# Two-phase macaron block (MoE feed-forward, banded relative-position attention, MoE feed-forward) with hand-written semaphores and per-engine loops over the batch

A Trainium2 kernel in raw Bass, reviewed for correctness before it was run.

## The reference

~~~python
import numpy as np
import jax
import jax.numpy as jnp
def _softmax(x, axis=-1):
    return jax.nn.softmax(x, axis=axis)
def _gelu(x):
    return jax.nn.gelu(x, approximate=True)
def _silu(x):
    return jax.nn.silu(x)
def _sigmoid(x):
    return jax.nn.sigmoid(x)
def _layernorm(x, axis=-1, eps=1e-05):
    m = jnp.mean(x, axis=axis, keepdims=True)
    v = jnp.var(x, axis=axis, keepdims=True)
    return (x - m) / jnp.sqrt(v + eps)
def _scatter_add(tgt, idx, src, axis=0):
    return tgt.at[idx].add(src)
def _segment_sum(src, seg, n):
    return jax.ops.segment_sum(src, seg, n)
kernel_name = 'mk_macaron_d1_jaxref_r8_444efa'
def setup_inputs(seed: int=0):
    np.random.seed(seed)
    _w = jnp.asarray
    def _L0_attn_setup():
        import jax, jax.numpy as jnp
        import numpy as np
        B, N, D = (1, 256, 128)
        H = 16
        HD = D // H
        MAX_REL = 100
        NUM_EMB = 2 * MAX_REL - 1
        NEG = 100000000.0
        def _rel_pos_logits(q_pos, rel_emb):
            L = q_pos.shape[0]
            pad_len = max(L - MAX_REL, 0)
            start = max(MAX_REL - L, 0)
            padded = jnp.pad(rel_emb, ((0, 0), (pad_len, pad_len), (0, 0)))
            used = padded[:, start:start + 2 * L - 1, :]
            q4 = q_pos.reshape(L, -1, H, HD)
            logits = jnp.einsum('lbhd,hmd->lbhm', q4, used)
            logits = logits.reshape(L, -1, 2 * L - 1)
            if pad_len > 0:
                logits = logits.at[:, :, :pad_len].add(-NEG)
                logits = logits.at[:, :, -pad_len:].add(-NEG)
            bh = logits.shape[1]
            x = jnp.pad(logits, ((0, 0), (0, 0), (0, 1)))
            x = jnp.transpose(x, (1, 0, 2)).reshape(bh, L * 2 * L)
            x = jnp.pad(x, ((0, 0), (0, L - 1)))
            x = x.reshape(bh, L + 1, 2 * L - 1)
            return x[:, :L, L - 1:]
        key = jax.random.key(seed)
        ks = jax.random.split(key, 6)
        x = jax.random.normal(ks[0], (B, N, D), dtype=jnp.float32)
        qkv_w = jax.random.normal(ks[1], (3 * D, D), dtype=jnp.float32) * 0.02
        qkv_b = jnp.zeros((3 * D,), dtype=jnp.float32)
        proj_w = jax.random.normal(ks[2], (D, D), dtype=jnp.float32) * 0.02
        proj_b = jnp.zeros((D,), dtype=jnp.float32)
        rel_emb = jax.random.normal(ks[3], (H, NUM_EMB, HD), dtype=jnp.float32) * HD ** (-0.5)
        return {'x': x, 'qkv_w': qkv_w, 'qkv_b': qkv_b, 'proj_w': proj_w, 'proj_b': proj_b, 'rel_emb': rel_emb}
    _L0_attn_in = _L0_attn_setup()
    def _L0_ffn_setup():
        import jax, jax.numpy as jnp
        import numpy as np
        DIM = 128
        HIDDEN = 512
        E = 8
        K = 2
        def _ffn_hidden(h, multiple_of=32):
            h = int(2 * h / 3)
            return multiple_of * ((h + multiple_of - 1) // multiple_of)
        EXP_HID = _ffn_hidden(HIDDEN)
        SH_HID = _ffn_hidden(HIDDEN // 2)
        def _swiglu(t, a, b, c):
            return jax.nn.silu(t @ a) * (t @ c) @ b
        key = jax.random.key(seed)
        ks = jax.random.split(key, 8)
        def xavier(k, shape, fan_in, fan_out):
            lim = np.sqrt(6.0 / (fan_in + fan_out)).astype(np.float32)
            return jax.random.uniform(k, shape, jnp.float32, -lim, lim)
        return {'x': jax.random.normal(ks[0], (2, 256, DIM), jnp.float32), 'gate_w': xavier(ks[1], (E, DIM), DIM, E), 'w1': xavier(ks[2], (E, DIM, EXP_HID), DIM, EXP_HID), 'w2': xavier(ks[3], (E, EXP_HID, DIM), EXP_HID, DIM), 'w3': xavier(ks[4], (E, DIM, EXP_HID), DIM, EXP_HID), 'sw1': xavier(ks[5], (DIM, SH_HID), DIM, SH_HID), 'sw2': xavier(ks[6], (SH_HID, DIM), SH_HID, DIM), 'sw3': xavier(ks[7], (DIM, SH_HID), DIM, SH_HID)}
    _L0_ffn_in = _L0_ffn_setup()
    _d = {'L0_attn_x': _L0_attn_in['x'], 'L0_attn_qkv_w': _L0_attn_in['qkv_w'], 'L0_attn_qkv_b': _L0_attn_in['qkv_b'], 'L0_attn_proj_w': _L0_attn_in['proj_w'], 'L0_attn_proj_b': _L0_attn_in['proj_b'], 'L0_attn_rel_emb': _L0_attn_in['rel_emb'], 'L0_ffn_gate_w': _L0_ffn_in['gate_w'], 'L0_ffn_w1': _L0_ffn_in['w1'], 'L0_ffn_w2': _L0_ffn_in['w2'], 'L0_ffn_w3': _L0_ffn_in['w3'], 'L0_ffn_sw1': _L0_ffn_in['sw1'], 'L0_ffn_sw2': _L0_ffn_in['sw2'], 'L0_ffn_sw3': _L0_ffn_in['sw3']}
    _x0 = _d['L0_attn_x']
    _d['L0_attn_x'] = jax.random.normal(jax.random.fold_in(jax.random.key(seed), 1), (4, 512, 128), dtype=_x0.dtype)
    del _x0
    return _d
def reference(L0_attn_x, L0_attn_qkv_w, L0_attn_qkv_b, L0_attn_proj_w, L0_attn_proj_b, L0_attn_rel_emb, L0_ffn_gate_w, L0_ffn_w1, L0_ffn_w2, L0_ffn_w3, L0_ffn_sw1, L0_ffn_sw2, L0_ffn_sw3):
    def _L0_attn_ref(x, qkv_w, qkv_b, proj_w, proj_b, rel_emb):
        import jax, jax.numpy as jnp
        import numpy as np
        B, N, D = (1, 256, 128)
        H = 16
        HD = D // H
        MAX_REL = 100
        NUM_EMB = 2 * MAX_REL - 1
        NEG = 100000000.0
        def _rel_pos_logits(q_pos, rel_emb):
            L = q_pos.shape[0]
            pad_len = max(L - MAX_REL, 0)
            start = max(MAX_REL - L, 0)
            padded = jnp.pad(rel_emb, ((0, 0), (pad_len, pad_len), (0, 0)))
            used = padded[:, start:start + 2 * L - 1, :]
            q4 = q_pos.reshape(L, -1, H, HD)
            logits = jnp.einsum('lbhd,hmd->lbhm', q4, used)
            logits = logits.reshape(L, -1, 2 * L - 1)
            if pad_len > 0:
                logits = logits.at[:, :, :pad_len].add(-NEG)
                logits = logits.at[:, :, -pad_len:].add(-NEG)
            bh = logits.shape[1]
            x = jnp.pad(logits, ((0, 0), (0, 0), (0, 1)))
            x = jnp.transpose(x, (1, 0, 2)).reshape(bh, L * 2 * L)
            x = jnp.pad(x, ((0, 0), (0, L - 1)))
            x = x.reshape(bh, L + 1, 2 * L - 1)
            return x[:, :L, L - 1:]
        b, n, d = x.shape
        qkv = x @ qkv_w.T + qkv_b
        qkv = qkv.reshape(b, n, 3, H, HD).transpose(2, 0, 3, 1, 4)
        q, k, v = (qkv[0], qkv[1], qkv[2])
        scale = 1.0 / np.sqrt(HD).astype(np.float32)
        logits = jnp.einsum('bhqd,bhkd->bhqk', q, k) * scale
        q_pos = jnp.transpose(q, (0, 2, 1, 3)).reshape(n, b * H, HD)
        pos = _rel_pos_logits(q_pos, rel_emb).reshape(b, H, n, n)
        probs = jax.nn.softmax(logits + pos, axis=-1)
        out = jnp.einsum('bhqk,bhkd->bhqd', probs, v)
        out = jnp.transpose(out, (0, 2, 1, 3)).reshape(b, n, d)
        return out @ proj_w.T + proj_b
    def _L0_ffn_ref(x, gate_w, w1, w2, w3, sw1, sw2, sw3):
        import jax, jax.numpy as jnp
        import numpy as np
        DIM = 128
        HIDDEN = 512
        E = 8
        K = 2
        def _ffn_hidden(h, multiple_of=32):
            h = int(2 * h / 3)
            return multiple_of * ((h + multiple_of - 1) // multiple_of)
        EXP_HID = _ffn_hidden(HIDDEN)
        SH_HID = _ffn_hidden(HIDDEN // 2)
        def _swiglu(t, a, b, c):
            return jax.nn.silu(t @ a) * (t @ c) @ b
        B, S, D = x.shape
        xt = x.reshape(-1, D)
        T = xt.shape[0]
        logits = xt @ gate_w.T
        scores = jax.nn.softmax(logits, axis=-1)
        topk_w, topk_i = jax.lax.top_k(scores, K)
        comb = jnp.zeros((T, E), x.dtype).at[jnp.arange(T)[:, None], topk_i].add(topk_w)
        y = jnp.zeros_like(xt)
        for e in range(E):
            y = y + comb[:, e:e + 1] * _swiglu(xt, w1[e], w2[e], w3[e])
        y = y.reshape(B, S, D)
        return y + _swiglu(x, sw1, sw2, sw3)
    x = L0_attn_x
    x = x + 0.5 * _L0_ffn_ref(_layernorm(x, axis=-1), L0_ffn_gate_w, L0_ffn_w1, L0_ffn_w2, L0_ffn_w3, L0_ffn_sw1, L0_ffn_sw2, L0_ffn_sw3)
    x = x + _L0_attn_ref(_layernorm(x, axis=-1), L0_attn_qkv_w, L0_attn_qkv_b, L0_attn_proj_w, L0_attn_proj_b, L0_attn_rel_emb)
    x = x + 0.5 * _L0_ffn_ref(_layernorm(x, axis=-1), L0_ffn_gate_w, L0_ffn_w1, L0_ffn_w2, L0_ffn_w3, L0_ffn_sw1, L0_ffn_sw2, L0_ffn_sw3)
    return x
_drawn_inputs = setup_inputs
def setup_inputs(seed=0):
    import zlib
    import numpy as np
    out = dict(_drawn_inputs(seed))
    spreads = {'L0_attn_qkv_b': (0.0, 0.316), 'L0_attn_proj_b': (0.0, 0.1)}
    factors = {'L0_attn_qkv_w': 8.0, 'L0_attn_rel_emb': 8.0}
    for name, (base, spread) in spreads.items():
        noise = np.random.default_rng([zlib.crc32(name.encode()), seed]).standard_normal(out[name].shape)
        drawn = base * np.exp(spread * noise) if base else spread * noise
        out[name] = jnp.asarray(drawn.astype(out[name].dtype))
    for name, factor in factors.items():
        out[name] = (out[name] * factor).astype(out[name].dtype)
    return out
~~~

## The kernel

A first version; none has passed the check yet.

The kernel computes the whole block on one core in two loops over the four batches. The first loop runs the first feed-forward half-step, projects q, k and v, and writes relative-position logits to DRAM in a skewed layout that also carries out the reference's batch/position reshuffle. The second loop reloads q, k and v, runs attention on a 328-column band around each query tile, and finishes with the second feed-forward half-step. Weights, x and the double-buffered work tiles stay in SBUF, and the cross-engine waits inside the loops are on counted semaphores whose targets are computed from the loop turn.

~~~python
from contextlib import ExitStack
import concourse.bass as bass
from concourse import mybir
ALU = mybir.AluOpType
ACT = mybir.ActivationFunctionType
AX = mybir.AxisListType.X
F32 = mybir.dt.float32
F32R = mybir.dt.float32r
BF16 = mybir.dt.bfloat16
P = 128
B, N, D = 4, 512, 128
NT = N // P
E, EH, SH = 8, 352, 192
EPS = 1e-5
H, HD = 16, 8
NJ = H // 4
REACH = 99
NREL = 2 * REACH + 1
RW = NREL + 1
WIN = P + 2 * (REACH + 1)
OFF = P - (REACH + 1)
NEG = -1e8
QW = 232
QL = 32
QP = QL + NREL + QL + 1
ROW = H * QP
QS = P * (ROW + 1)
SCALE = float(1.0 / (8.0 ** 0.5))
def chunks(width):
    return [(c, min(P, width - c)) for c in range(0, width, P)]
EC, SC = chunks(EH), chunks(SH)
XC = [SC] + [EC] * E
UNITS = [(x, c) for x in range(E + 1) for c in range(len(XC[x]))]
NU = len(UNITS)
QT_CHUNKS = [[t for t in (qt - 1, qt, qt + 1) if 0 <= t < NT] for qt in range(NT)]
def head_steps():
    steps = []
    for n in range(NT * H + H):
        if n < NT * H:
            steps += [("dot", n), ("score", n)]
        if 0 <= n - 2 < NT * H:
            steps += [("turn", n - 2), ("exp", n - 2)]
        m = n - 3
        if 0 <= m < NT * H:
            steps.append(("pv", m))
            if m % H == H - 1:
                steps.append(("norm", m // H))
        if m >= H and m % H == 1:
            steps.append(("oT", m // H - 1))
        if m >= H and m % H == 3:
            steps += [("proj", m // H - 1), ("add", m // H - 1)]
    return steps
STEPS = head_steps()
TURNED = [s for s in STEPS if s[0] in ("turn", "oT", "proj")]
def slot(kind, n):
    return 4 + TURNED.index((kind, n)) % 3
class Count:
    def __init__(self, sem, *pers):
        self.sem, self.pers = sem, pers
    def wait_before(self, eng, b):
        k, turn = b
        eng.wait_ge(self.sem, turn * self.pers[k] + B * sum(self.pers[:k]))
    def wait(self, eng, b, n):
        k, turn = b
        eng.wait_ge(self.sem, turn * self.pers[k] + (B * sum(self.pers[:k]) + n))
def macaron_kernel(nc, x_d, gate_d, w1_d, w2_d, w3_d, sw1_d, sw2_d, sw3_d, wq_d, wk_d, wv_d, bq_d, bk_d, bv_d,
                   wp_d, bp_d, rel_d, ident_d, part_d, tri_d, out_d, scratch, qk_d, v_d):
    with ExitStack() as ctx:
        def sb(name, shape, dt=F32):
            return ctx.enter_context(nc.sbuf_tensor(name, shape, dt))
        def count(name, *pers):
            return Count(ctx.enter_context(nc.semaphore(name)), *pers)
        def sem(name):
            return ctx.enter_context(nc.semaphore(name))
        bank = ctx.enter_context(nc.psum_tensor("bank", [P, 8, 512], F32))
        w1 = sb("w1", [P, E, EH]); w3 = sb("w3", [P, E, EH]); w2 = sb("w2", [P, E, len(EC), D])
        sw1 = sb("sw1", [P, SH]); sw3 = sb("sw3", [P, SH]); sw2 = sb("sw2", [P, len(SC), D])
        gate = sb("gate", [P, E])
        wq = sb("wq", [P, NJ, P]); wk = sb("wk", [P, NJ, P]); wv = sb("wv", [P, D]); wp = sb("wp", [P, D])
        bq = sb("bq", [P, NJ]); bk = sb("bk", [P, NJ]); bks = sb("bks", [P, NJ]); bv = sb("bv", [P, D]); bp = sb("bp", [P, D])
        part = sb("part", [P, 6])
        rel = sb("rel", [P, NJ, RW]); rel_hi = sb("rel_hi", [P, NJ, RW], F32R); relr = sb("relr", [P, NJ, RW], F32R)
        ident = sb("ident", [P, P]); ident_b = sb("ident_b", [P, P], BF16); ones_b = sb("ones_b", [P, P], BF16)
        tri = sb("tri", [P, E, E])
        mhalf = sb("mhalf", [P, NT])
        x = sb("x", [P, B * NT, D])
        stats = sb("stats", [P, NT, 6]); mv = sb("mv", [P, NT, 2]); ve = sb("ve", [P, NT]); rstd = sb("rstd", [P, NT])
        xn = sb("xn", [P, NT, D]); xnT = sb("xnT", [P, N])
        gmax = sb("gmax", [P, NT]); gl = sb("gl", [P, NT, E]); gp = sb("gp", [P, NT, E]); gsum = sb("gsum", [P, NT])
        ginv = sb("ginv", [P, NT]); above = sb("above", [P, NT, E, E]); level = sb("level", [P, NT, E, E])
        rank = sb("rank", [P, NT, E]); comb = sb("comb", [P, NT, E])
        th = sb("th", [P, 2, N]); hs = sb("hs", [P, 2, N]); gT = sb("gT", [P, 2, len(EC), N]); acc = sb("acc", [P, NT, D])
        hi = sb("hi", [P, 2, N], F32R); lo = sb("lo", [P, 2, N])
        qk = sb("qk", [P, 2 * NJ, N], F32R); v = sb("v", [P, NT, H, HD + 1])
        rl = sb("rl", [P, 2, 4, 2, QP])
        skew = sb("skew", [P, 2, H, WIN])
        sc = sb("sc", [P, 3, 3 * P]); smax = sb("smax", [P, 4]); shift = sb("shift", [P, 2, P], BF16)
        pT = sb("pT", [P, 2, 3 * P])
        orec = sb("orec", [P, H]); on = sb("on", [P, 2, H, HD]); onT = sb("onT", [P, 2, P]); xb = sb("xb", [P, NT, D])
        s_w = sem("s_w"); s_wffn = sem("s_wffn"); s_x = sem("s_x"); s_cst = sem("s_cst"); s_rel = sem("s_rel")
        paced = sem("paced")
        s_stats = count("s_stats", 2 * NT, NT); s_mv = count("s_mv", 2 * NT, NT); s_ve = count("s_ve", 2, 1)
        s_rstd = count("s_rstd", 2, 1); s_xn = count("s_xn", 2, 1); s_tr = count("s_tr", 2, 1); s_xnT = count("s_xnT", 2, 1)
        s_gate = count("s_gate", 1, 1); s_gl = count("s_gl", 2, 2); s_gp = count("s_gp", 1, 1); s_gv = count("s_gv", 8, 8)
        s_comb = count("s_comb", 1, 1)
        s_h = count("s_h", NU, NU); s_th = count("s_th", NU, NU); s_hs = count("s_hs", NU, NU); s_g = count("s_g", NU, NU)
        s_y = count("s_y", E + 1, E + 1); s_acc = count("s_acc", E + 1, E + 1)
        s_v = count("s_v", 1); s_vb = count("s_vb", 1)
        s_p = count("s_p", 2 * NJ); s_hi = count("s_hi", 2 * NJ); s_lo = count("s_lo", 2 * NJ); s_qk = count("s_qk", 2 * NJ)
        NR = 2 * NJ
        s_r = count("s_r", NR); s_rl = [count(f"s_rl{i}", NR // 2) for i in range(2)]
        s_rw = [count(f"s_rw{i}", 32 * NR // 2, 0) for i in range(2)]
        s_qkvw = count("s_qkvw", 32, 0)
        s_tile = [count(f"s_tile{i}", 0, 32) for i in range(NT)]
        s_sk = [count(f"s_sk{i}", 0, 64 * NT // 2) for i in range(2)]
        NH = NT * H
        s_s = count("s_s", 0, NH); s_sc = count("s_sc", 0, NH); s_shift = count("s_shift", 0, NH); s_t = count("s_t", 0, NH)
        s_pT = count("s_pT", 0, NH); s_pv = count("s_pv", 0, NH); s_orec = count("s_orec", 0, NT); s_on = count("s_on", 0, NT)
        s_xb = count("s_xb", 0, NT); s_ot = count("s_ot", 0, NT); s_onT = count("s_onT", 0, NT); s_y2 = count("s_y2", 0, NT)
        s_x2 = count("s_x2", 0, NT); s_out = sem("s_out")
        block = ctx.enter_context(nc.Block())
        def hold(eng):
            eng.sem_inc(paced, 1)
        def xt(b, t):
            return x[:, bass.ds(b[1] * NT + t, 1), :].rearrange("p a d -> p (a d)")
        def scores_window(qt):
            return (REACH + 1 if qt == 0 else 0), (WIN - (REACH + 1) if qt == NT - 1 else WIN)
        @block.sync
        def _(sp):
            sp.dma_start(x[:], x_d.rearrange("b (t p) d -> p (b t) d", p=P)).then_inc(s_x, 16)
            for dst, src in ((ident, ident_d), (gate, gate_d), (tri, tri_d)):
                sp.dma_start(dst[:], src).then_inc(s_w, 16)
            sp.dma_start(sw1[:], sw1_d).then_inc(s_wffn, 16)
            sp.dma_start(sw3[:], sw3_d).then_inc(s_wffn, 16)
            for c, (r, m) in enumerate(SC):
                sp.dma_start(sw2[0:m, c, :], sw2_d[r:r + m, :]).then_inc(s_wffn, 16)
            sp.dma_start(w1[:], w1_d.rearrange("e d h -> d e h")).then_inc(s_wffn, 16)
            sp.dma_start(w3[:], w3_d.rearrange("e d h -> d e h")).then_inc(s_wffn, 16)
            for c, (r, m) in enumerate(EC):
                sp.dma_start(w2[0:m, :, c, :], w2_d[:, r:r + m, :].rearrange("e p d -> p e d")).then_inc(s_wffn, 16)
            for dst, src in ((wq, wq_d), (wk, wk_d), (wv, wv_d), (wp, wp_d), (bq, bq_d), (bk, bk_d), (bv, bv_d), (bp, bp_d),
                             (part, part_d), (rel, rel_d)):
                sp.dma_start(dst[:], src).then_inc(s_w, 16)
            with sp.Fori(0, B) as turn:
                b = (0, turn)
                s_vb.wait(sp, b, 1)
                hold(sp)
                s_qk.wait(sp, b, 2 * NJ)
                hold(sp)
                sp.dma_start(qk_d[bass.ds(turn, 1)].rearrange("a p f -> (a p) f"),
                             qk[:].bitcast(F32).rearrange("p j n -> p (j n)")).then_inc(s_qkvw.sem, 16)
                sp.dma_start(v_d[bass.ds(turn, 1)].rearrange("a p f -> (a p) f"),
                             v[:].rearrange("p t h d -> p (t h d)")).then_inc(s_qkvw.sem, 16)
                for n in range(NR):
                    pair, j = divmod(n, NJ)
                    s_rl[n % 2].wait(sp, b, n // 2 + 1)
                    hold(sp)
                    for i in range(2):
                        dst = bass.AP(scratch.tensor, scratch.offset + turn * QS + ((2 * pair + i) * NT * QS + 4 * j * QP),
                                      [[ROW + 1, P], [QP, 4], [1, QP - 1]])
                        sp.dma_start(dst, rl[:, n % 2, :, i, 0:QP - 1]).then_inc(s_rw[n % 2].sem, 16)
            for i in range(2):
                sp.wait_ge(s_rw[i].sem, B * s_rw[i].pers[0])
            sp.wait_ge(s_qkvw.sem, B * 32)
            with sp.Fori(0, B) as turn:
                b = (1, turn)
                def load_tile(turn, t):
                    sp.dma_start(qk[:, :, t * P:(t + 1) * P].bitcast(F32),
                                 qk_d[bass.ds(turn, 1)].rearrange("a p (j n) -> (a p) j n", n=N)[:, :, t * P:(t + 1) * P])\
                        .then_inc(s_tile[t].sem, 16)
                    sp.dma_start(v[:, t].rearrange("p h d -> p (h d)"),
                                 v_d[bass.ds(turn, 1)].rearrange("a p (t f) -> (a p) t f", t=NT)[:, t, :])\
                        .then_inc(s_tile[t].sem, 16)
                s_tr.wait_before(sp, b)
                hold(sp)
                for qt in range(NT):
                    if qt == 0:
                        for t in range(NT):
                            load_tile(turn, t)
                    if qt >= 2:
                        s_sc.wait(sp, b, (qt - 1) * H)
                        hold(sp)
                    for a in range(4):
                        src = bass.AP(scratch.tensor, scratch.offset + turn * (NT * QS) + (qt * QS + 32 * a * (ROW + 1) + QL - 1),
                                      [[ROW, 32], [QP, H], [1, QW]])
                        sp.dma_start(skew[32 * a:32 * a + 32, qt % 2, :, 32 * a:32 * a + QW], src).then_inc(s_sk[qt % 2].sem, 16)
            sp.wait_ge(s_out, 16 * B)
        @block.gpsimd
        def _(pool):
            nc.gpsimd.memset(skew[:], NEG).then_inc(s_cst, 1)
            nc.gpsimd.memset(rl[:], NEG).then_inc(s_cst, 1)
            nc.gpsimd.memset(mhalf[:], -0.5).then_inc(s_cst, 1)
            nc.gpsimd.memset(ones_b[:], 1.0).then_inc(s_cst, 1)
            nc.gpsimd.memset(v[:], 1.0).then_inc(s_cst, 1)
            nc.gpsimd.memset(sc[:], NEG).then_inc(s_cst, 1)
            pool.wait_ge(s_w, 16 * 13)
            nc.gpsimd.tensor_copy(ident_b[:], ident[:]).then_inc(s_cst, 1)
            pool.wait_ge(s_cst, 7)
            def rsqrt(b, l):
                s_ve.wait(pool, b, l + 1)
                nc.gpsimd.tensor_tensor(rstd[:], ve[:], mhalf[:], ALU.pow).then_inc(s_rstd.sem, 1)
            with pool.Fori(0, B) as turn:
                b = (0, turn)
                rsqrt(b, 0)
                rsqrt(b, 1)
            with pool.Fori(0, B) as turn:
                b = (1, turn)
                for n in range(NH):
                    s_sc.wait(pool, b, n + 1)
                    hold(pool)
                    if n >= 2:
                        s_t.wait(pool, b, n - 1)
                        hold(pool)
                    nc.gpsimd.tensor_scalar(shift[:, n % 2, :], ident[:], smax[:, n % 4:n % 4 + 1], -1.0,
                                            ALU.mult, ALU.mult).then_inc(s_shift.sem, 1)
                rsqrt(b, 0)
        @block.vector
        def _(dve):
            dve.wait_ge(s_w, 16 * 13)
            dve.wait_ge(s_x, 16)
            nc.vector.tensor_copy(rel_hi[:], rel[:]).then_inc(s_rel, 1)
            nc.vector.tensor_scalar(bks[:], bk[:], SCALE, None, ALU.mult).then_inc(s_rel, 1)
            dve.wait_ge(s_rel, 1)
            fl = "p j r -> p (j r)"
            nc.vector.tensor_scalar(rel[:], rel[:], part[:, 4:5], None, ALU.mult).then_inc(s_rel, 1)
            dve.wait_ge(s_rel, 3)
            nc.vector.scalar_tensor_tensor(relr[:].rearrange(fl), rel_hi[:].bitcast(F32).rearrange(fl), part[:, 3:4],
                                           rel[:].rearrange(fl), ALU.mult, ALU.add).then_inc(s_rel, 1)
            dve.wait_ge(s_cst, 7)
            def layernorm(b, l):
                if l == 1:
                    s_acc.wait(dve, b, E + 1)
                    hold(dve)
                if b[0] == 1:
                    s_x2.wait(dve, b, NT)
                    hold(dve)
                for t in range(NT):
                    nc.vector.bn_stats(stats[:, t, :], xt(b, t)).then_inc(s_stats.sem, 1)
                s_stats.wait(dve, b, l * NT + NT)
                hold(dve)
                for t in range(NT):
                    nc.vector.bn_aggr(mv[:, t, :], stats[:, t, :]).then_inc(s_mv.sem, 1)
                s_mv.wait(dve, b, l * NT + NT)
                nc.vector.tensor_scalar(ve[:], mv[:, :, 1], EPS, None, ALU.add).then_inc(s_ve.sem, 1)
                s_rstd.wait(dve, b, l + 1)
                hold(dve)
                for t in range(NT):
                    ins = nc.vector.tensor_scalar(xn[:, t, :], xt(b, t), mv[:, t, 0:1],
                                                  rstd[:, t:t + 1], ALU.subtract, ALU.mult)
                ins.then_inc(s_xn.sem, 1)
            def gating(b):
                def step(ins, n):
                    ins.then_inc(s_gv.sem, 1)
                    s_gv.wait(dve, b, n)
                logits = bank[:, 7, 0:NT * E].rearrange("p (t e) -> p t e", e=E)
                s_gate.wait(dve, b, 1)
                nc.vector.tensor_reduce(gmax[:], logits, AX, ALU.max).then_inc(s_gl.sem, 1)
                s_gl.wait(dve, b, 1)
                nc.vector.tensor_tensor(gl[:], logits, gmax[:].unsqueeze(2).broadcast_to([P, NT, E]),
                                        ALU.subtract).then_inc(s_gl.sem, 1)
                s_gp.wait(dve, b, 1)
                other = gp[:].unsqueeze(2).broadcast_to([P, NT, E, E])
                own = gp[:].unsqueeze(3).broadcast_to([P, NT, E, E])
                step(nc.vector.tensor_tensor(above[:], other, own, ALU.is_gt), 1)
                step(nc.vector.tensor_tensor(level[:], other, own, ALU.is_ge), 2)
                step(nc.vector.tensor_tensor(level[:], level[:], tri[:].unsqueeze(1).broadcast_to([P, NT, E, E]),
                                             ALU.mult), 3)
                step(nc.vector.tensor_tensor(above[:], above[:], level[:], ALU.max), 4)
                nc.vector.tensor_reduce(rank[:], above[:], AX, ALU.add).then_inc(s_gv.sem, 1)
                nc.vector.tensor_reduce(gsum[:], gp[:], AX, ALU.add).then_inc(s_gv.sem, 1)
                s_gv.wait(dve, b, 6)
                nc.vector.reciprocal(ginv[:], gsum[:]).then_inc(s_gv.sem, 1)
                nc.vector.scalar_tensor_tensor(comb[:], rank[:], 1.5, gp[:], ALU.is_lt, ALU.mult).then_inc(s_gv.sem, 1)
                s_gv.wait(dve, b, 8)
                nc.vector.scalar_tensor_tensor(comb[:], comb[:], 0.25, ginv[:].unsqueeze(2).broadcast_to([P, NT, E]),
                                               ALU.mult, ALU.mult).then_inc(s_comb.sem, 1)
            def hidden(b, u):
                xi, c = UNITS[u]
                m = XC[xi][c][1]
                n = u
                s_th.wait(dve, b, n + 1)
                nc.vector.scalar_tensor_tensor(hs[0:m, u % 2, :], th[0:m, u % 2, :], 1.0, bank[0:m, u % 2, :],
                                               ALU.add, ALU.mult).then_inc(s_hs.sem, 1)
                s_hs.wait(dve, b, n + 1)
                nc.vector.tensor_tensor(gT[0:m, xi % 2, c, :], hs[0:m, u % 2, :], bank[0:m, 2 + u % 2, :],
                                        ALU.mult).then_inc(s_g.sem, 1)
            def gather(b, xi):
                n = xi
                s_y.wait(dve, b, n + 1)
                hold(dve)
                if xi == 1:
                    s_comb.wait(dve, b, 1)
                    hold(dve)
                if xi:
                    s_acc.wait(dve, b, n)
                    hold(dve)
                for t in range(NT):
                    w = comb[:, t, xi - 1:xi] if xi else 0.25
                    before = acc[:, t, :] if xi else xt(b, t)
                    after = acc[:, t, :] if xi < E else xt(b, t)
                    ins = nc.vector.scalar_tensor_tensor(after, bank[:, 4 + xi % 2, t * D:(t + 1) * D], w, before,
                                                         ALU.mult, ALU.add)
                ins.then_inc(s_acc.sem, 1)
            def ffn(b):
                layernorm(b, 0)
                gating(b)
                u = 0
                for xi in range(E + 1):
                    for c in range(len(XC[xi])):
                        hidden(b, u)
                        u += 1
                    if xi:
                        gather(b, xi - 1)
                gather(b, E)
            def split(b, i):
                wide = bank[:, 4 + i % 2, :]
                bias = (bq if i < NJ else bk)[:, i % NJ:i % NJ + 1]
                s_hi.wait(dve, b, i + 1)
                whole = part[:, 2:3] if i < NJ else part[:, 5:6]
                nc.vector.tensor_scalar(lo[:, i % 2, :], wide, bias, whole, ALU.add, ALU.mult).then_inc(s_lo.sem, 1)
                s_lo.wait(dve, b, i + 1)
                keep = part[:, 0:1] if i < NJ else part[:, 3:4]
                nc.vector.scalar_tensor_tensor(qk[:, i, :], hi[:, i % 2, :].bitcast(F32), keep, lo[:, i % 2, :], ALU.mult, ALU.add).then_inc(s_qk.sem, 1)
            def relative(b, n):
                s_r.wait(dve, b, n + 1)
                if n >= 2:
                    s_rw[n % 2].wait(dve, b, 32 * (n // 2))
                src = bank[:, 4 * (n % 2):4 * (n % 2) + 4, 0:2 * RW].rearrange("p g (t r) -> p g t r", t=2)[:, :, :, 0:NREL]
                nc.vector.tensor_copy(rl[:, n % 2, :, :, QL:QL + NREL], src).then_inc(s_rl[n % 2].sem, 1)
            def scores(b, n):
                qt, h = divmod(n, H)
                lo_c, hi_c = scores_window(qt)
                s_s.wait(dve, b, n + 1)
                hold(dve)
                if h == 0:
                    s_sk[qt % 2].wait(dve, b, 64 * (qt // 2 + 1))
                    hold(dve)
                if n >= 3:
                    s_t.wait(dve, b, n - 2)
                    hold(dve)
                nc.vector.tensor_tensor_reduce(sc[:, n % 3, OFF + lo_c:OFF + hi_c], bank[:, n % 4, lo_c:hi_c],
                                               skew[:, qt % 2, h, lo_c:hi_c], 1.0, -3e38, ALU.add, ALU.max,
                                               smax[:, n % 4:n % 4 + 1]).then_inc(s_sc.sem, 1)
            def normalize(b, qt):
                o = bank[:, 7, 0:H * (HD + 1)].rearrange("p (h d) -> p h d", h=H)
                s_pv.wait(dve, b, (qt + 1) * H)
                nc.vector.reciprocal(orec[:], o[:, :, HD]).then_inc(s_orec.sem, 1)
                s_orec.wait(dve, b, qt + 1)
                nc.vector.tensor_tensor(on[:, qt % 2], o[:, :, 0:HD], orec[:].unsqueeze(2).broadcast_to([P, H, HD]),
                                        ALU.mult).then_inc(s_on.sem, 1)
            def project(b, qt):
                s_y2.wait(dve, b, qt + 1)
                hold(dve)
                nc.vector.tensor_tensor(xt(b, qt), bank[:, slot("proj", qt), 0:D],
                                        xb[:, qt, :], ALU.add).then_inc(s_x2.sem, 1)
            with dve.Fori(0, B) as turn:
                b = (0, turn)
                ffn(b)
                layernorm(b, 1)
                s_v.wait(dve, b, 1)
                nc.vector.tensor_tensor(v[:, :, :, 0:HD],
                                        bank[:, 7, :].rearrange("p (t h d) -> p t h d", t=NT, h=H),
                                        bv[:].rearrange("p (h d) -> p h d", h=H).unsqueeze(1).broadcast_to([P, NT, H, HD]),
                                        ALU.add).then_inc(s_vb.sem, 1)
                for i in range(2 * NJ):
                    split(b, i)
                for n in range(0, NR, 2):
                    relative(b, n)
                s_qkvw.wait(dve, b, 32)
                hold(dve)
            with dve.Fori(0, B) as turn:
                b = (1, turn)
                for t in range(NT):
                    nc.vector.tensor_tensor(xb[:, t, :], xt(b, t), bp[:], ALU.add).then_inc(s_xb.sem, 1)
                s_xb.wait(dve, b, NT)
                hold(dve)
                for kind, n in STEPS:
                    if kind == "score":
                        scores(b, n)
                    if kind == "norm":
                        normalize(b, n)
                    if kind == "add":
                        project(b, n)
                ffn(b)
        @block.scalar
        def _(act):
            act.wait_ge(s_w, 16 * 13)
            act.wait_ge(s_rel, 2)
            def flip(b, l):
                s_tr.wait(act, b, l + 1)
                nc.scalar.copy(xnT[:], bank[:, 6, :]).then_inc(s_xnT.sem, 1)
            def ffn(b):
                flip(b, 0)
                s_gl.wait(act, b, 2)
                nc.scalar.activation(gp[:], gl[:], ACT.Exp).then_inc(s_gp.sem, 1)
                for u, (xi, c) in enumerate(UNITS):
                    m = XC[xi][c][1]
                    n = u
                    s_h.wait(act, b, n + 1)
                    if u >= 2:
                        s_hs.wait(act, b, n - 1)
                    nc.scalar.activation(th[0:m, u % 2, :], bank[0:m, u % 2, :], ACT.Tanh, scale=0.5).then_inc(s_th.sem, 1)
            with act.Fori(0, B) as turn:
                b = (0, turn)
                ffn(b)
                flip(b, 1)
                for i in range(2 * NJ):
                    s_p.wait(act, b, i + 1)
                    if i >= 2:
                        s_qk.wait(act, b, i - 1)
                    if i < NJ:
                        nc.scalar.activation(hi[:, i % 2, :], bank[:, 4 + i % 2, :], ACT.Identity,
                                             bias=bq[:, i % NJ:i % NJ + 1]).then_inc(s_hi.sem, 1)
                    else:
                        nc.scalar.activation(hi[:, i % 2, :], bank[:, 4 + i % 2, :], ACT.Identity, scale=SCALE,
                                             bias=bks[:, i % NJ:i % NJ + 1]).then_inc(s_hi.sem, 1)
                for n in range(1, NR, 2):
                    s_r.wait(act, b, n + 1)
                    if n >= 2:
                        s_rw[n % 2].wait(act, b, 32 * (n // 2))
                    src = bank[:, 4 * (n % 2):4 * (n % 2) + 4, 0:2 * RW].rearrange("p g (t r) -> p g t r", t=2)[:, :, :, 0:NREL]
                    nc.scalar.copy(rl[:, n % 2, :, :, QL:QL + NREL], src).then_inc(s_rl[n % 2].sem, 1)
            with act.Fori(0, B) as turn:
                b = (1, turn)
                for kind, n in STEPS:
                    if kind == "exp":
                        qt = n // H
                        w = len(QT_CHUNKS[qt]) * P
                        s_t.wait(act, b, n + 1)
                        if n >= 2:
                            s_pv.wait(act, b, n - 1)
                        nc.scalar.activation(pT[:, n % 2, 0:w], bank[:, slot("turn", n), 0:w], ACT.Exp).then_inc(s_pT.sem, 1)
                    if kind == "oT":
                        s_ot.wait(act, b, n + 1)
                        if n >= 2:
                            s_y2.wait(act, b, n - 1)
                        nc.scalar.copy(onT[:, n % 2, :], bank[:, slot("oT", n), 0:P]).then_inc(s_onT.sem, 1)
                ffn(b)
                s_acc.wait(act, b, E + 1)
                hold(act)
                act.dma_start(out_d[bass.ds(turn, 1)].rearrange("a (t p) d -> p (a t) d", p=P),
                             x[:, bass.ds(turn * NT, NT), :]).then_inc(s_out, 16)
        @block.tensor
        def _(pe):
            pe.wait_ge(s_cst, 7)
            pe.wait_ge(s_rel, 4)
            pe.wait_ge(s_w, 16 * 13)
            pe.wait_ge(s_wffn, 16 * (4 + 2 + 3))
            mm = nc.tensor.matmul
            def flip(b, l):
                s_xn.wait(pe, b, l + 1)
                for t in range(NT):
                    ins = nc.tensor.transpose(bank[:, 6, t * P:(t + 1) * P], xn[:, t, :], ident[:])
                ins.then_inc(s_tr.sem, 1)
                s_xnT.wait(pe, b, l + 1)
            def up(b, u):
                xi, c = UNITS[u]
                r, m = XC[xi][c]
                if u >= 2:
                    s_g.wait(pe, b, u - 1)
                a, g3 = (w1[:, xi - 1, r:r + m], w3[:, xi - 1, r:r + m]) if xi else (sw1[:, r:r + m], sw3[:, r:r + m])
                mm(bank[0:m, u % 2, :], a, xnT[:], start=True, stop=True)
                mm(bank[0:m, 2 + u % 2, :], g3, xnT[:], start=True, stop=True).then_inc(s_h.sem, 1)
            def down(b, xi):
                n = xi
                last = sum(len(XC[i]) for i in range(xi + 1))
                s_g.wait(pe, b, last)
                if xi >= 2:
                    s_acc.wait(pe, b, n - 1)
                for t in range(NT):
                    for c, (r, m) in enumerate(XC[xi]):
                        w = w2[0:m, xi - 1, c, :] if xi else sw2[0:m, c, :]
                        ins = mm(bank[:, 4 + xi % 2, t * D:(t + 1) * D], gT[0:m, xi % 2, c, t * P:(t + 1) * P], w,
                                 start=(c == 0), stop=(c == len(XC[xi]) - 1))
                ins.then_inc(s_y.sem, 1)
            def ffn(b):
                flip(b, 0)
                for t in range(NT):
                    ins = mm(bank[:, 7, t * E:(t + 1) * E], xnT[:, t * P:(t + 1) * P], gate[:], start=True, stop=True)
                ins.then_inc(s_gate.sem, 1)
                u = 0
                for xi in range(E + 1):
                    for c in range(len(XC[xi])):
                        up(b, u)
                        u += 1
                    if xi:
                        down(b, xi - 1)
                down(b, E)
            with pe.Fori(0, B) as turn:
                b = (0, turn)
                ffn(b)
                flip(b, 1)
                for t in range(NT):
                    ins = mm(bank[:, 7, t * D:(t + 1) * D], xnT[:, t * P:(t + 1) * P], wv[:], start=True, stop=True)
                ins.then_inc(s_v.sem, 1)
                for i in range(2 * NJ):
                    if i >= 2:
                        s_lo.wait(pe, b, i - 1)
                    w = (wq if i < NJ else wk)[:, i % NJ, :]
                    mm(bank[:, 4 + i % 2, :], w, xnT[:], start=True, stop=True).then_inc(s_p.sem, 1)
                for n in range(NR):
                    pair, j = divmod(n, NJ)
                    if n == 0:
                        s_qk.wait(pe, b, 2 * NJ)
                    if n == 1:
                        s_vb.wait(pe, b, 1)
                    if n >= 2:
                        s_rl[n % 2].wait(pe, b, n // 2)
                    for i in range(2):
                        for g in range(4):
                            r = slice(32 * g, 32 * g + 32)
                            q4 = qk[r, j, 2 * pair + i:N:4]
                            ins = mm(bank[:, 4 * (n % 2) + g, i * RW:(i + 1) * RW], q4, relr[r, j, :], start=True, stop=True)
                    ins.then_inc(s_r.sem, 1)
                for i in range(2):
                    s_rl[i].wait(pe, b, NR // 2)
                    hold(pe)
            with pe.Fori(0, B) as turn:
                b = (1, turn)
                def free_slot(kind, n):
                    i = TURNED.index((kind, n))
                    if i >= 3:
                        was, m = TURNED[i - 3]
                        {"turn": s_pT, "oT": s_onT, "proj": s_x2}[was].wait(pe, b, m + 1)
                for kind, n in STEPS:
                    qt, h = divmod(n, H)
                    if kind == "dot":
                        j, g = divmod(h, 4)
                        r = slice(32 * g, 32 * g + 32)
                        lo_c, hi_c = scores_window(qt)
                        k0 = qt * P - (REACH + 1)
                        if n >= 4:
                            s_sc.wait(pe, b, n - 3)
                        if h == 0:
                            for t in QT_CHUNKS[qt]:
                                s_tile[t].wait(pe, b, 32)
                                hold(pe)
                        ins = mm(bank[:, n % 4, lo_c:hi_c], qk[r, j, qt * P:(qt + 1) * P], qk[r, NJ + j, k0 + lo_c:k0 + hi_c],
                                 start=True, stop=True)
                        ins.then_inc(s_s.sem, 1)
                    if kind == "turn":
                        tiles = QT_CHUNKS[qt]
                        first = tiles[0] - qt + 1
                        out = bank[:, slot("turn", n), 0:len(tiles) * P]
                        free_slot("turn", n)
                        s_shift.wait(pe, b, n + 1)
                        mm(out.rearrange("p (c q) -> p c q", q=P), ones_b[:],
                           shift[:, n % 2, :].unsqueeze(1).broadcast_to([P, len(tiles), P]), start=True, stop=False)
                        for i in range(len(tiles)):
                            ins = mm(out[:, i * P:(i + 1) * P], sc[:, n % 3, (first + i) * P:(first + i + 1) * P], ident[:],
                                     start=False, stop=(i == len(tiles) - 1), is_transpose=True)
                        ins.then_inc(s_t.sem, 1)
                    if kind == "pv":
                        if h == 0 and qt:
                            s_on.wait(pe, b, qt)
                        s_pT.wait(pe, b, n + 1)
                        tiles = QT_CHUNKS[qt]
                        for i, kt in enumerate(tiles):
                            ins = mm(bank[:, 7, h * (HD + 1):(h + 1) * (HD + 1)], pT[:, n % 2, i * P:(i + 1) * P], v[:, kt, h, :],
                                     start=(i == 0), stop=(i == len(tiles) - 1))
                        ins.then_inc(s_pv.sem, 1)
                    if kind == "oT":
                        s_on.wait(pe, b, n + 1)
                        free_slot("oT", n)
                        nc.tensor.transpose(bank[:, slot("oT", n), 0:P], on[:, n % 2].rearrange("p h d -> p (h d)"),
                                            ident[:]).then_inc(s_ot.sem, 1)
                    if kind == "proj":
                        s_onT.wait(pe, b, n + 1)
                        free_slot("proj", n)
                        mm(bank[:, slot("proj", n), 0:D], onT[:, n % 2, :], wp[:], start=True,
                           stop=True).then_inc(s_y2.sem, 1)
                s_x2.wait(pe, b, NT)
                ffn(b)
_OUTS = [((B, N, D), "float32")]
def kernel(**inputs):
    import numpy as _np
    import concourse.bacc as _bacc
    from concourse import mybir as _mybir
    from concourse.bass_utils import run_bass_kernel_spmd as _run
    a = {k.replace("L0_", ""): _np.asarray(v) for k, v in inputs.items()}
    def copies(w):
        w = w.reshape(NJ, 4, 1, HD, -1)
        return _np.broadcast_to(w, (NJ, 4, 4, HD, w.shape[-1])).reshape(NJ, P, -1)
    wqkv, bqkv = a["attn_qkv_w"].reshape(3, D, D), a["attn_qkv_b"].reshape(3, D)
    rel = _np.zeros((H, HD, RW), _np.float32)
    rel[:, :, :NREL] = a["attn_rel_emb"].transpose(0, 2, 1)
    part = _np.zeros((4, 4, HD, 6), _np.float32)
    for c in range(4):
        for at, low in ((0, c % 2), (3, c // 2)):
            part[:, c, :, at] = -1.0 if low else 1.0
            part[:, c, :, 2 if at == 0 else 4] = 1.0 if low else 0.0
        part[:, c, :, 5] = SCALE * (c // 2)
    arrays = {
        "x": a["attn_x"], "gate": a["ffn_gate_w"].T, "w1": a["ffn_w1"], "w2": a["ffn_w2"], "w3": a["ffn_w3"],
        "sw1": a["ffn_sw1"], "sw2": a["ffn_sw2"], "sw3": a["ffn_sw3"],
        "wq": copies(wqkv[0]).transpose(2, 0, 1), "wk": copies(wqkv[1]).transpose(2, 0, 1), "wv": wqkv[2].T,
        "bq": copies(bqkv[0])[:, :, 0].T, "bk": copies(bqkv[1])[:, :, 0].T, "bv": _np.tile(bqkv[2], (P, 1)),
        "wp": a["attn_proj_w"].T, "bp": _np.tile(a["attn_proj_b"], (P, 1)),
        "rel": copies(rel.reshape(H * HD, RW)).transpose(1, 0, 2),
        "ident": _np.eye(P, dtype=_np.float32), "part": part.reshape(P, 6),
        "tri": _np.broadcast_to(_np.tril(_np.ones((E, E), _np.float32), -1), (P, E, E)),
    }
    nc = _bacc.Bacc("TRN2", target_bir_lowering=False, num_devices=1)
    by_name = {k: _np.ascontiguousarray(arrays[n]) for n in ("x", "gate", "w1", "w2", "w3", "sw1", "sw2", "sw3") for k in [n]}
    by_name.update({k: _np.ascontiguousarray(arrays[k]) for k in ("wq", "wk", "wv", "bq", "bk", "bv", "wp", "bp", "rel", "ident", "part", "tri")})
    args = [nc.dram_tensor(f"in_{k}", v.shape, _mybir.dt.from_np(v.dtype), kind="ExternalInput").ap() for k, v in by_name.items()]
    for i, (shape, dtype) in enumerate(_OUTS):
        args.append(nc.dram_tensor(f"out_{i}", shape, _mybir.dt.from_np(_np.dtype(dtype)), kind="ExternalOutput").ap())
    scratch = nc.dram_tensor("scratch", (B * NT * QS,), _mybir.dt.float32, kind="Internal").ap()
    qk = nc.dram_tensor("qk_rows", (B, P, 2 * NJ * N), _mybir.dt.float32, kind="Internal").ap()
    v = nc.dram_tensor("v_rows", (B, P, NT * H * (HD + 1)), _mybir.dt.float32, kind="Internal").ap()
    macaron_kernel(nc, *args, scratch, qk, v)
    r = _run(nc, [{f"in_{k}": v for k, v in by_name.items()}], core_ids=[0])
    return r.results[0]["out_0"]
~~~

## The check

The check is the build for the chip, then a run in the instruction-level simulator with its race detector on. The run must end, and the outputs must be finite and agree with the reference within bounds. The ways it can end:

A. it passes
B. a data race: two accesses to the same memory (SBUF, PSUM or DRAM) that nothing orders, a PSUM bank conflict among them
C. a semaphore race: a wait that different increments can meet, or an increment or clear that is not ordered with a wait and can change what the wait sees
D. deadlock or hang: instructions wait on each other for ever, whether the build finds the cycle, the simulator stops, or the run times out
E. NaN or inf turns up in an output or on the way
F. wrong values: finite, but they differ from the reference by more than the check allows
G. a read of memory that was never written or still holds another tile's data, or an access out of bounds
H. the build refuses the kernel: no space, an operand or instruction that the hardware rules do not allow, or a check of the builder such as low-precision accumulation
I. the chip stops the program with an error

## The review, before the run

**Space.** The SBUF tensors add up to about 186 KiB per partition, which fits. `bank` takes all eight PSUM banks. The totals `16 * 13` and `16 * (4 + 2 + 3)` match the DMAs issued, and `s_cst` reaches 7.

**Feed-forward.**
- `up` reuses banks `u % 2` and `2 + u % 2` after `s_g.wait(pe, b, u - 1)`.
- `th` is guarded by `s_hs`, and `down` waits on `s_acc`.
- `gT` is safe because `hidden` for `xi` follows `gather(xi-2)`.
- `(tanh(u/2)+1)*u` is twice silu, so 0.25 is the right factor. The rank test with `tri` breaks ties toward the lower index.

**Layout.** Flat row 4l+b' sends query l to batch l//128, position 4(l%128)+b'. `q4 = qk[r, j, 2 * pair + i:N:4]` and the scratch offsets agree with that. On the read side the element index is 31 + c − p, within 0..262, all of which were written. It gives key − query = c − p − 100, which matches `k0`. The edge columns of `sc`, `rl` and `skew` keep their NEG memset.

**Attention pipeline.**
- Dots rotate over banks 0–3 behind `s_sc`.
- Turned outputs rotate over banks 4–6 behind `free_slot`.
- Bank 7 is guarded by `s_on`.
- `sc`, `smax`, `shift`, `pT`, `on` and `onT` each have a wait that covers their depth.
- Walking `STEPS` for PE, DVE, ACT and Pool shows no cycle. `oT(3)` falls at m=65 and `proj(3)` at m=67, both inside the range.
- `s_tr.wait_before(sp, b)` protects `qk`, `v` and `skew` at the start of each second-loop turn after the first.

**Semaphores.** `s_rl[0]` is incremented only by DVE and `s_rl[1]` only by ACT. Every shared DMA semaphore is waited on at its full running total. `paced` has many writers but no waiter.

**Least trusted place: `rl` across turns of the first loop.** Two halves, `rl[:, n % 2]`, are filled by DVE (even n) and ACT (odd n). SP then drains each half with two DMAs that add 32 to `s_rw[n % 2]`. The refill guard is:

`if n >= 2: s_rw[n % 2].wait(dve, b, 32 * (n // 2))`

- In one turn DVE fills n = 0, 2, 4, 6 and waits for +32, +64 and +96. The fourth pair of DMAs (n=6), which brings the count to +128, is not awaited in that turn.
- In the next turn n=0 skips the wait, although `turn*128 + 0` would have been the right target. DVE's `tensor_copy` into `rl[:, 0, ...]` therefore has no order against the n=6 DMAs still reading that half.
- ACT has the same hole between n=7 and the next turn's n=1.

Other possible orderings do not close it:
- `s_qkvw.wait(dve, b, 32)` covers the q/k/v stores, which SP issues before that turn's `rl` DMAs. The next turn's `s_qkvw` wait comes after the relative copies.
- PE's closing waits on `s_rl` show that the fills ended, not the drains.
- SP waits on `s_rw` only after all four turns.
- Issue order on SP's queue proves nothing about completion. The Trainium skill's "DMA: Bandwidth & Descriptors" says that the completion semaphore is the ordering a kernel author has.

A whole feed-forward pass lies between the two accesses, so the values would probably survive. A detector that works from ordering reports the pair on turn 1.

**Remaining doubts.**
- `is_transpose=True` with `start=False` depends on an fp32 transpose accumulating.
- `qk`, an F32R matmul operand, is reloaded through an F32 bitcast.
- Pool must accept `ALU.pow`.

Any of these could be refused or misbehave, but each looks intentional and plausible. The hi/lo split through `part` reconstructs the full product, so numerics look fine.

Chances: A 0.14, B 0.63, C 0.03, D 0.03, E 0.02, F 0.05, G 0.02, H 0.07, I 0.01.

Forecast: B

## The result

The version failed with a data race.

~~~text
RaceCondition: Single-core race (core 0)
WRITE(rl) without proper synchronization with prior op READ(rl) that updates s_rw0 to 112, but this WRITE only waited on s_rw0 >= 96. The prior op is SDMA packets on HWDGE queue of SP (qSPDynamicHW) engines 0,1,2,3,4,5,6,7,8,9,10,11,12,13,14,15 (#37 on engine 0).
Prior Instruction I-188 :  SP DMACopy out=[dt.float32@scratch_set:R[SP_tmp_186][[4225, 128], [264, 4], [1, 263]], R64[SP_bcreg1_lo:SP_bcreg1_hi]] in=[dt.float32@rl_set:[[4224, 128], [528, 4], [1, 263]], R64[SP_bcreg1_lo:SP_bcreg1_hi]] queue=qSPDynamicHW mode=Copy oob_is_err=True cce_op=AluOpType.bypass single_packet=False ant_dge_precooked=True  update:S[s_rw0]+=16
Current Instruction I-1257 : DVE TensorCopy wait:S[s_r]>=R[DVE_tmp_922] out=[dt.float32@rl_set+32:[[4224, 128], [264, 8], [1, 199]]] in=[dt.float32@bank_set:[[4096, 128], [512, 4], [200, 2], [1, 199]]]  update:S[s_rl0]++1
~~~

## The repair

A later version passed the same check. Against the failing version:

~~~diff
--- before.py
+++ after.py
@@ -368,6 +368,8 @@
                     relative(b, n)
                 s_qkvw.wait(dve, b, 32)
                 hold(dve)
+                s_rw[0].wait(dve, b, 32 * NR // 2)
+                hold(dve)
             with dve.Fori(0, B) as turn:
                 b = (1, turn)
                 for t in range(NT):
@@ -420,6 +422,8 @@
                         s_rw[n % 2].wait(act, b, 32 * (n // 2))
                     src = bank[:, 4 * (n % 2):4 * (n % 2) + 4, 0:2 * RW].rearrange("p g (t r) -> p g t r", t=2)[:, :, :, 0:NREL]
                     nc.scalar.copy(rl[:, n % 2, :, :, QL:QL + NREL], src).then_inc(s_rl[n % 2].sem, 1)
+                s_rw[1].wait(act, b, 32 * NR // 2)
+                hold(act)
             with act.Fori(0, B) as turn:
                 b = (1, turn)
                 for kind, n in STEPS:
~~~

## Which parts matter

Each of these was run through the same check:

- only the part of the repair at lines 371 to 371 (from `with dve.Fori(0, B) as turn:`) of the failing version: failed with a data race, as before
- only the part of the repair at lines 423 to 423 (from `with act.Fori(0, B) as turn:`) of the failing version: passed the check

## Why

The fault is the refill guard of `rl` in the first loop. Both fillers use the same form:

`if n >= 2: s_rw[n % 2].wait(dve, b, 32 * (n // 2))`

ACT has the same line with `act`. Each half of `rl` is filled four times per turn, and SP drains every fill with two DMAs that add 16 each. DVE fills half 0 at n = 0, 2, 4 and 6, waiting for 32, 64 and 96 before the last three. The drain of the n = 6 fill takes `s_rw0` from 96 to 128, and no one waits for it before the next turn. There n = 0 skips the wait, although the buffer is no longer fresh.

The message's numbers fit turn 0 followed by turn 1. "updates s_rw0 to 112" is the seventh increment of `s_rw0`: two DMAs each for n = 0, 2 and 4, then the i = 0 DMA of n = 6. "only waited on s_rw0 >= 96" is DVE's last such wait, the one before its n = 6 fill. DVE's next write into half 0 is the turn 1 copy at n = 0, printed as `rl_set+32` with a wait on `s_r` only. "#37 on engine 0" also agrees, if numbering starts at 0: SP issues 23 loads, two stores and twelve `rl` DMAs before this one.

ACT has the matching hole. It fills half 1 at n = 1, 3, 5 and 7, and the drain of n = 7 is not awaited before n = 1 of the next turn.

The repair adds a wait at the end of each filler's loop body, for `32 * NR // 2` = 128 past the turn's base. That is the full count of the half's drains.

The separate runs show that the ACT lines alone pass and the DVE lines alone do not.

- **DVE lines alone.** They settle n = 6. SP issues the n = 7 DMAs later, so the completion of n = 6 says nothing about them, and ACT's next fill of half 1 stays unordered. That run's message is not printed, so this identification is inferred.
- **ACT lines alone.** ACT waits until every n = 7 DMA is complete. SP issued n = 6 before n = 7 on the same queue. The message lists all 16 engines for the n = 6 DMA, and the n = 7 DMAs have the same shape. Complete n = 7 drains therefore imply finished n = 6 reads. The knowledge reaches DVE because ACT runs in order: after its wait, ACT's next-turn Exp increments `s_gp`, and DVE passes `s_gp.wait(dve, b, 1)` before its n = 0 copy.

So the ACT lines cure the race. The DVE lines are not needed for the check, but they state half 0's own dependency directly, without leaning on SP's issue order.

The evidence does not settle whether the added `hold` calls matter, since they were not tried apart from the waits. Dropping `if n >= 2:` from both guards, so that n = 0 and n = 1 wait for the turn's base of 128 per completed turn, should also close both holes (not run).

## On a chip

By the code nothing orders the overwrite with the DMA read, so a late DMA could put the next batch's relative logits into this batch's scratch rows. A whole feed-forward pass lies between the two, so damage is unlikely in practice, but no chip run is shown. The page "DMA: Bandwidth & Descriptors" of the Trainium skill gives only the full completion count, or a later completion on the same queue and engines, as grounds for taking the read as finished.

## The review in hindsight

The review was right, and the step that decided it was counting the guard over one whole turn and then into the next: waits of +32, +64 and +96, a fourth drain to +128 that no one awaits, and n = 0 skipping the wait. The tool's 96 is the last of those waits, and its 112 is the count after the first of the two DMAs that take it from 96 to 128.

One statement was right where it was used, since no DMA issued after the drain in question was awaited before the overwrite, but it is too broad as a general rule: "Issue order on SP's queue proves nothing about completion." A DMA's issue alone proves nothing. But the complete count of a later DMA on the same queue and the same 16 engines does show that the earlier one has finished reading, and the run with only the ACT lines passed. The review called the ACT hole the same as the DVE one and did not note that closing the ACT hole also closes the other. SP's loop `for n in range(NR)` puts n = 7 last, which makes the ACT wait the stronger one. The forecast did not depend on this.

## What to carry to other kernels

When a ring of buffers is refilled inside a loop, count the guard across the back edge: a test such as `if n >= 2` exempts the first fills of every turn, while after turn 0 the buffer is free only once the last drains of the turn before have finished. Compare the last value waited for in a turn with the count after that turn's final drain; here it was 96 against 128. A wait on the full count of a queue's last DMA can show that earlier ones on that queue have finished reading, but check that it runs on every engine they used; a wait on an earlier DMA says nothing about a later one.
